# A change to a kernel

A Trainium2 kernel in raw Bass. Each change is traced through the code before it is run; then its result is given, and at the end why.

## The inputs

The reference program's inputs, by name, type and shape:

~~~text
L0_attn_x: float32 [8, 512, 128]
L0_attn_Wq: float32 [128, 128]
L0_attn_bq: float32 [128]
L0_attn_Wdown: float32 [128, 32]
L0_attn_bdown: float32 [32]
L0_attn_Wup: float32 [32, 256]
L0_attn_bup: float32 [256]
L0_attn_Wout: float32 [128, 128]
L0_attn_bout: float32 [128]
L0_ffn_ln1_weight: float32 [128]
L0_ffn_ln1_bias: float32 [128]
L0_ffn_ln2_weight: float32 [128]
L0_ffn_ln2_bias: float32 [128]
L0_ffn_qkv_weight: float32 [192, 128]
L0_ffn_proj_weight: float32 [128, 128]
L0_ffn_router_weight: float32 [128, 8]
L0_ffn_moe_w1: float32 [8, 128, 256]
L0_ffn_moe_w2: float32 [8, 256, 128]
~~~

## The kernel

This version passes the check below. Parts that the changes do not touch are left out, as marked.

~~~python
from contextlib import ExitStack
import numpy as np
import concourse.bass as bass
from concourse import mybir
F32 = mybir.dt.float32
BF16 = mybir.dt.bfloat16
U32 = mybir.dt.uint32
ALU = mybir.AluOpType
ACT = mybir.ActivationFunctionType
AX_X = mybir.AxisListType.X
P = 128
S, T, D = 8, 512, 128
TT = T // P
NT = S * TT
H, HD = 16, 8
LAT = 32
G, QH = 4, 4
GW = (QH + 2) * HD
QKV = G * GW
# ... lines 20 to 25 left out
SCALE = float(1.0 / np.sqrt(np.float32(HD)))
NEG = -3.0e38
CHUNK = S // 2
HELPED = 2
def build(nc, x, wq, bq, wdown, bdown, wupk, wupv, wout, bout, ln1w, ln1b, ln2w, ln2b,
          wqkv, wproj, wrouter, w1, w2, cos, sin, identf, ones1, tri, allones, rev8, ebase, dump, out):
    slots_d = nc.dram_tensor("slot_rows", (SLOTS + S * T * TOPK, D), F32, kind="Internal").ap()
    expert_d = nc.dram_tensor("expert_rows", (SLOTS, D), F32, kind="Internal").ap()
    with ExitStack() as ctx:
# ... lines 35 to 40 left out
        def room(of, at, *shape):
            n = int(np.prod(shape))
            names = [f"a{k}" for k in range(len(shape))]
            return of[:, at:at + n].rearrange(f"p ({' '.join(names)}) -> p {' '.join(names)}", **dict(zip(names, shape)))
        given = dict(identf=identf, ln1w=ln1w, ln1b=ln1b, wqkv=wqkv, wdown=wdown, bdown=bdown, wq=wq, bq=bq, ones1=ones1,
                     wupk=wupk, wupv=wupv, cos=cos, sin=sin, wproj=wproj, ln2w=ln2w, ln2b=ln2b, wrouter=wrouter,
                     wout=wout, bout=bout.partition_broadcast(P), rev8=rev8, ebase=ebase, dump=dump, tri=tri, allones=allones)
        sizes = dict(identf=[P, P], ln1w=[P, 1], ln1b=[P, 1], wqkv=[P, QKV], wdown=[P, LAT], bdown=[LAT, 1], wq=[P, D], bq=[1, D],
                     ones1=[1, P], wupk=[LAT + 1, D], wupv=[LAT + 1, D], cos=[P, TT * D], sin=[P, TT * D], wproj=[P, D],
                     ln2w=[P, 1], ln2b=[P, 1], wrouter=[P, E], wout=[P, D], bout=[P, D], rev8=[P, E], ebase=[P, E],
                     dump=[P, TOPK * NT], tri=[P, P], allones=[P, P])
        C = {n: sb("c_" + n, sizes[n], BF16 if n in ("tri", "allones") else F32) for n in given}
        xn_all = sb("xn_all", [P, S, TT, D])
        qkv_all = sb("qkv_all", [P, S, TT * QKV])
        qkv_t = qkv_all[:].rearrange("p s (a c) -> p s a c", a=TT)
        z2_all = qkv_all[:, :, 0:TT * D].rearrange("p s (a d) -> p s a d", a=TT)
        q_all = sb("q_all", [P, S, TT * D])
        k_all = sb("k_all", [P, S, TT * D])
        v_all = sb("v_all", [P, S, TT * D])
        prodA = sb("prodA", [P, 2, 2048])
        prodB = sb("prodB", [P, 2, 2048])
        score = sb("score", [P, 2, TT * H * H])
        hmax = sb("hmax", [P, 2, TT * H])
        hsum = sb("hsum", [P, 2, TT * H])
        ao = sb("ao", [P, 2, TT, D])
        stat = sb("stat", [P, NT, 6])
        mom = sb("mom", [P, 6, NT])
# ... lines 68 to 75 stand in the diff
        aoc = room(flat, 5120, 2, TT, D)
        bT = room(flat, 6144, T)
        t1 = room(flat, 6656, 2, TT * D)
        t2 = room(flat, 7680, 2, TT * D)
        t3 = room(flat, 8704, 2, TT * D)
        turned_k = ((t1[:, 1], t2[:, 1]), (t3[:, 0], t3[:, 1]))
        xe = room(flat, 0, 2, CT, D)
        xeT = room(flat, 2 * CAP, CAP)
        hT = room(flat, 3 * CAP, FH, CAP)
        ye = room(flat, 5 * CAP, 2, CT, D)
        w1_sb = room(flat, 7 * CAP, 2, FF)
        w2_sb = room(flat, 7 * CAP + 2 * FF, 2, FH, D)
        yg = room(flat, 0, 2, TT, TOPK, D)
        fb = room(flat, 2048, 2, TT, D)
        gb = room(flat, 3072, 2, TT, D)
        xr = room(flat, 4096, 2, TT, D)
        aoT = sb("aoT", [P, T])
        prodqk = prodA[:].rearrange("p l (t s q d) -> p l t s q d", t=S, s=S, q=QH)
        prodpv = prodB[:].rearrange("p l (t s q d) -> p l t s q d", t=S, s=S, q=QH)
        sc = score[:, 0, 0:2 * S * S * QH].rearrange("p (l t s q) -> p l t s q", l=2, t=S, s=S)
        sc2 = score[:, 0, 2 * S * S * QH:].rearrange("p (l t s q) -> p l t s q", l=2, t=S, s=S)
# ... lines 97 to 104 left out
        fit1 = sb("fit1", [P, NT])
        gate = sb("gate", [P, TOPK, NT])
        gate_s = sb("gate_s", [P, 2, TOPK, TT])
        mask16 = sb("mask16", [P, NT, E], BF16)
        gather_at = sb("gather_at", [P, TOPK, NT], U32)
        scatter_at = sb("scatter_at", [P, TOPK, NT], U32)
# ... lines 111 to 118 stand in the diff
            attn_ready attn_done
            xeT_ready xeT_done fc1_ready gelu_done fc2_ready ye_done
            gate_in f_step f_done silu_done gate_done res_done""".split()
        W = {n: sem(n) for n in names}
        x_in, w_in, xe_in, ye_out, gathered, tail_in, y_out = ([sem(f"{n}{i}") for i in range(2)] for n in (
            "x_in", "w_in", "xe_in", "ye_out", "gathered", "tail_in", "y_out"))
        block = ctx.enter_context(nc.Block())
        def ev(half, par):
            return 2 * half + par
        def after(half, par):
            return (half, 1) if par == 0 else (half + 1, 0)
        def wait_past(eng, name, count):
            if not isinstance(count, int) or count > 0:
                eng.wait_ge(W[name] if isinstance(name, str) else name, count)
        def staggered(eng, first, second):
            first(0, 0, False)
            first(0, 1, False)
            second(0, 0, False)
            first(1, 0, True)
            second(0, 1, False)
            with eng.Fori(1, S // 2 - 1) as half:
                for par in range(2):
                    first(*after(half, par), True)
                    second(half, par, True)
            first(S // 2 - 1, 1, True)
            second(S // 2 - 1, 0, True)
            second(S // 2 - 1, 1, True)
        def in_pairs(eng, body):
            body(0, 0, False)
            body(0, 1, False)
            with eng.Fori(1, S // 2) as half:
                for par in range(2):
                    body(half, par, True)
        n_consts = 16 * len(given)
# ... lines 153 to 166 left out
        def value_products(eng, half, par, lg):
            at = (2 * par + lg) * GW + (QH + 1) * HD
# ... lines 169 to 172 left out
        def qk_product(eng, dst, s, sp, a):
            at = slice(a * D, (a + 1) * D)
# ... lines 175 to 184 left out
        def _(sp):
            for s in range(S):
                sp.dma_start(xn_all[:, s], x[s].rearrange("(a p) d -> p a d", p=P)).then_inc(x_in[s // CHUNK], 16)
            for n, src in given.items():
                sp.dma_start(C[n][:], src).then_inc(W["consts_in"], 16)
            sp.wait_ge(W["zero_done"], 1)
            for k in range(CT):
                sp.dma_start(slots_d[k * E * P:(k + 1) * E * P, :].rearrange("(p a) d -> p a d", p=P),
                             zeros[:].broadcast_to([P, E, D])).then_inc(W["zero_out"], 16)
            def load(half, par):
                e = ev(half, par)
                sp.dma_start(w1_sb[:, par], w1[e]).then_inc(w_in[par], 16)
                sp.dma_start(w2_sb[:, par], w2[e].rearrange("(f p) d -> p f d", p=P)).then_inc(w_in[par], 16)
                sp.dma_start(xe[:, par], slots_d[bass.ds(e * CAP, CAP), :].rearrange("(a p) d -> p a d", p=P)).then_inc(xe_in[par], 16)
            def store(half, par):
                e = ev(half, par)
                sp.wait_ge(W["ye_done"], 3 * (e + 1))
                sp.dma_start(expert_d[bass.ds(e * CAP, CAP), :].rearrange("(a p) d -> p a d", p=P), ye[:, par]).then_inc(ye_out[par], 16)
# ... lines 203 to 207 left out
            with sp.Fori(0, E // 2 - 1) as half:
# ... lines 209 to 213 left out
            def residual_in(half, par):
                sp.dma_start(xr[:, par], x[ev(half, par)].rearrange("(a p) d -> p a d", p=P)).then_inc(tail_in[par], 16)
            def result_out(half, par):
                s = ev(half, par)
# ... lines 218 to 222 left out
            with sp.Fori(0, S // 2 - 1) as half:
                for par in range(2):
                    result_out(half, par)
                    residual_in(half + 1, par)
            result_out(S // 2 - 1, 0)
            result_out(S // 2 - 1, 1)
        @block.vector
        def _(dve):
            V = nc.vector
# ... lines 232 to 238 stand in the diff
                ins.then_inc(W[name], 1)
                count[name] += 1
                dve.wait_ge(W[name], count[name])
            def statistics(first, last):
                with dve.Fori(first, last) as s:
                    for a in range(TT):
                        i = V.bn_stats(stat[:, s * TT + a, :], xn_all[:, s, a, :])
                    i.then_inc(W["moments"], 1)
                count["moments"] += last - first
                dve.wait_ge(W["moments"], count["moments"])
            def deviations(first, last, row, devs):
                J = slice(first * TT, last * TT)
                even, odd = stat[:, J, 1], stat[:, J, 4]
                mean, inv, dif, sq = (mom[:, r, J] for r in (row, row + 1, 4, 5))
                V.tensor_tensor(mean, even, odd, ALU.add)
                V.tensor_tensor(dif, even, odd, ALU.subtract)
                link("moments", V.tensor_tensor(sq, stat[:, J, 2], stat[:, J, 5], ALU.add))
                V.tensor_scalar(mean, mean, 0.5, None, ALU.mult)
                link("moments", V.tensor_tensor(dif, dif, dif, ALU.mult))
                V.scalar_tensor_tensor(inv, dif, float(D // 4), sq, ALU.mult, ALU.add).then_inc(W["moments"], 1)
                count["moments"] += 1
                dve.wait_ge(W["dev_done"], devs)
                link("moments", V.reciprocal(inv, inv))
            for c in range(2):
                first, last = c * CHUNK, (c + 1) * CHUNK
                dve.wait_ge(x_in[c], 16 * CHUNK)
                statistics(first, last)
                deviations(first, last, 0, 2 * c + 1)
                with dve.Fori(first, last) as s:
                    for a in range(TT):
                        i = V.tensor_scalar(xn_all[:, s, a, :], xn_all[:, s, a, :], mom[:, 0, bass.ds(s * TT + a, 1)],
                                            mom[:, 1, bass.ds(s * TT + a, 1)], ALU.subtract, ALU.mult)
                    i.then_inc(W["norm1"], 1)
# ... lines 272 to 309 stand in the diff
                for lg in range(2):
                    dve.wait_ge(W["qk_prod"], 2 * u + lg + 1)
                    for t in range(S):
                        i = V.tensor_reduce(sc[:, lg, t, t:S, :], prodqk[:, lg, t, t:S, :, :], AX_X, ALU.add)
                    i.then_inc(W["qk_score"], 1)
                dve.wait_ge(W["qk_score"], 2 * u + 2)
                V.tensor_reduce(smax, sc.rearrange("p l t s q -> p l (s q) t"), AX_X, ALU.max).then_inc(W["s_max"], 1)
                dve.wait_ge(W["s_max"], u + 1)
                if some:
# ... lines 319 to 329 stand in the diff
                V.reciprocal(ssum, ssum).then_inc(W["s_rsum"], 1)
# ... lines 331 to 358 stand in the diff
            def third_norm(half, par, steady):
                s = ev(half, par)
                if steady:
                    dve.wait_ge(W["z2_kept"], s - 1)
                    dve.wait_ge(W["z2T_ready"], s - 1)
                for a in range(TT):
                    i = V.tensor_scalar(zb[:, par, a, :], xn_all[:, s, a, :], mom[:, 0, bass.ds(s * TT + a, 1)],
                                        mom[:, 1, bass.ds(s * TT + a, 1)], ALU.subtract, ALU.mult)
                i.then_inc(W["z2_done"], 1)
            def keep_logits(half, par, steady):
                s = ev(half, par)
                dve.wait_ge(W["logit_ready"], s + 1)
                V.tensor_copy(logit[:].rearrange("p (s a) e -> p s (a e)", a=TT)[:, s, :], bank[6 + par][:, 0:TT * E]).then_inc(W["logit_kept"], 1)
            staggered(dve, third_norm, keep_logits)
            def step(ins):
                link("route", ins)
            lg = logit[:]
# ... lines 376 to 378 left out
            for k in range(TOPK):
                step(V.tensor_reduce(best[:, k, :], lg, AX_X, ALU.max))
                step(V.tensor_tensor(tmp8[:], lg, best[:, k, :].unsqueeze(2).broadcast_to([P, NT, E]), ALU.is_equal))
                step(V.tensor_tensor(tmp8[:], tmp8[:], each(C["rev8"]), ALU.mult))
                step(V.tensor_reduce(tmp1[:], tmp8[:], AX_X, ALU.max))
                step(V.tensor_tensor(onehot[:, k], tmp8[:], full(tmp1), ALU.is_equal))
                if k == 0:
                    step(V.scalar_tensor_tensor(lg, onehot[:, 0], NEG, lg, ALU.mult, ALU.add))
            V.tensor_tensor(tmp1[:], best[:, 1, :], best[:, 0, :], ALU.subtract).then_inc(W["diff_done"], 1)
            dve.wait_ge(W["route_exp"], 1)
            step(V.tensor_scalar(tmp1[:], gate[:, 1, :], 1.0, None, ALU.add))
            step(V.reciprocal(gate[:, 0, :], tmp1[:]))
            step(V.tensor_tensor(gate[:, 1, :], gate[:, 1, :], gate[:, 0, :], ALU.mult))
            V.tensor_tensor(mask16[:], onehot[:, 0], onehot[:, 1], ALU.add).then_inc(W["mask_done"], 1)
            dve.wait_ge(W["pos_ready"], 1)
            tot = bank[1][:, 0:NT * E].rearrange("p (n e) -> p n e", e=E)
            pos = bank[0][:, 0:NT * E].rearrange("p (n e) -> p n e", e=E)
            step(V.tensor_copy(cum[:, 0], tot))
            src, sh = 0, 1
            while sh < NT:
                step(V.tensor_copy(cum[:, 1 - src, 0:sh, :], cum[:, src, 0:sh, :]))
                step(V.tensor_tensor(cum[:, 1 - src, sh:, :], cum[:, src, sh:, :], cum[:, src, 0:NT - sh, :], ALU.add))
# ... lines 401 to 419 left out
            def multiply_add(done, call, s, sp, helped, kind):
                own = TT - 1 if helped else TT
                def total(a):
# ... lines 423 to 427 left out
                    if kind == "qk":
                        return V.tensor_reduce(score[:, sp, a * H * H:(a + 1) * H * H], src.rearrange("p (m d) -> p m d", d=HD), AX_X, ALU.add)
                    return V.tensor_reduce(ao[:, sp, a, :], src.rearrange("p (m g) -> p m g", g=H), AX_X, ALU.add)
                mult = qk_product if kind == "qk" else pv_product
                if not isinstance(call, int) or call > 0:
                    dve.wait_ge(W["sum_done"], (TT - 1) * call)
                for a in range(own):
                    if a >= 2:
                        total(a - 2).then_inc(W["sum_done"], 1)
                        dve.wait_ge(W["sum_done"], (TT - 1) * call + a - 1)
                    mult(V, prodA[:, a % 2, :], s, sp, a).then_inc(W["prod_done"], 1)
                for a in range(own - 2, TT - 1):
                    total(a).then_inc(W["sum_done"], 1)
                total(TT - 1).then_inc(W["score_done" if kind == "qk" else "out_sum"], 1)
            rows = lambda v: v.rearrange("p (m g) -> p m g", g=H)
            over = lambda v: v.unsqueeze(2).broadcast_to([P, TT * H, H])
            def batch(half, par, s, done, helped, more, more_helped):
                dve.wait_ge(W["score_done"], s + 1)
                V.tensor_reduce(hmax[:, par, :], rows(score[:, par]), AX_X, ALU.max).then_inc(W["row_max"], 1)
                dve.wait_ge(W["row_max"], s + 1)
                V.tensor_tensor(rows(score[:, par]), rows(score[:, par]), over(hmax[:, par, :]), ALU.subtract).then_inc(W["row_diff"], 1)
# ... lines 449 to 453 left out
                if not isinstance(s, int) or s >= 1:
                    wait_past(dve, "attn_ready", s)
                    V.tensor_tensor(q_all[:, s - 1, :].rearrange("p (a d) -> p a d", a=TT), bank[7][:].rearrange("p (a d) -> p a d", a=TT),
                                    C["bout"][:].unsqueeze(1).broadcast_to([P, TT, D]), ALU.add).then_inc(W["attn_done"], 1)
                dve.wait_ge(W["row_exp"], s + 1)
                V.tensor_reduce(hsum[:, par, :], rows(score[:, par]), AX_X, ALU.add).then_inc(W["row_sum"], 1)
# ... lines 460 to 463 left out
                    dve.wait_ge(W["ao_ready"], s - 1)
                if more:
                    dve.wait_ge(W["score_done"], s + 2)
                multiply_add(done, 2 * s + 2 if more else 2 * S - 1, s, par, helped, "pv")
                dve.wait_ge(W["out_sum"], s + 1)
# ... lines 469 to 474 stand in the diff
            batch(0, 1, 1, 12, False, True, True)
            with dve.Fori(1, S // 2 - 1) as half:
                for par in range(2):
                    s = ev(half, par)
                    batch(half, par, s, 6 * s + 7, True, True, True)
# ... lines 480 to 482 left out
            V.tensor_tensor(q_all[:, S - 1, :].rearrange("p (a d) -> p a d", a=TT), bank[7][:].rearrange("p (a d) -> p a d", a=TT),
                            C["bout"][:].unsqueeze(1).broadcast_to([P, TT, D]), ALU.add).then_inc(W["attn_done"], 1)
            dve.wait_ge(W["attn_done"], S)
            with dve.Fori(0, S // 2) as half:
                for par in range(2):
                    s = ev(half, par)
# ... lines 489 to 491 left out
                    for a in range(TT):
                        i = V.scalar_tensor_tensor(fb[:, par, a, :], yg[:, par, a, 0, :], gate_s[:, par, 0, a:a + 1], xn_all[:, s, a, :], ALU.mult, ALU.add)
                    i.then_inc(W["f_step"], 1)
                    dve.wait_ge(W["f_step"], s + 1)
                    for a in range(TT):
                        i = V.scalar_tensor_tensor(fb[:, par, a, :], yg[:, par, a, 1, :], gate_s[:, par, 1, a:a + 1], fb[:, par, a, :], ALU.mult, ALU.add)
                    i.then_inc(W["f_done"], 1)
                    dve.wait_ge(W["silu_done"], s + 1)
                    V.tensor_tensor(gb[:, par].rearrange("p a d -> p (a d)"), gb[:, par].rearrange("p a d -> p (a d)"), q_all[:, s, :], ALU.mult).then_inc(W["gate_done"], 1)
                    dve.wait_ge(W["gate_done"], s + 1)
                    dve.wait_ge(tail_in[par], 16 * (half + 1))
                    V.tensor_tensor(xr[:, par], xr[:, par], gb[:, par], ALU.add).then_inc(W["res_done"], 1)
        @block.tensor
        def _(pe):
            M = nc.tensor
            pe.wait_ge(W["consts_in"], n_consts)
            pe.wait_ge(W["filled"], 1)
            def transposes(dst, src):
                for a in range(TT):
                    i = M.transpose(dst[:, a * P:(a + 1) * P], src[:, a, :], C["identf"][:])
                return i
            def projected(dst, src, weight, width=D, stop=True):
# ... lines 514 to 551 stand in the diff
                if steady:
                    pe.wait_ge(W["bT_done"], s - 1)
                transposes(bank[par], aoc[:, par]).then_inc(W["bT_ready"], 1)
            def project_block(half, par, steady):
                s = ev(half, par)
                pe.wait_ge(W["bT_done"], s + 1)
# ... lines 558 to 564 stand in the diff
                s = ev(half, par)
                pe.wait_ge(W["z2_done"], s + 1)
                if steady:
                    pe.wait_ge(W["x2T_done"], s - 1)
                transposes(bank[4 + par], zb[:, par]).then_inc(W["z2T_ready"], 1)
            def router(half, par, steady):
                s = ev(half, par)
                pe.wait_ge(W["x2T_done"], s + 1)
                if steady:
                    pe.wait_ge(W["logit_kept"], s - 1)
                projected(bank[6 + par], lnT[:, par, :], C["wrouter"], E).then_inc(W["logit_ready"], 1)
            staggered(pe, turn_normed, router)
            pe.wait_ge(W["mask_done"], 1)
            mask = mask16[:].rearrange("p n e -> p (n e)")
            M.matmul(bank[0][:, 0:NT * E], C["tri"][:], mask, start=True, stop=True)
            M.matmul(bank[1][:, 0:NT * E], C["allones"][:], mask, start=True, stop=True).then_inc(W["pos_ready"], 1)
            pe.wait_ge(W["index_done"], 1)
            def expert(half, par):
                e = ev(half, par)
# ... lines 584 to 586 left out
                for q in range(3):
                    for a in range(4 * q, min(4 * q + 4, CT)):
                        i = M.transpose(bank[q][:, (a % 4) * P:(a % 4 + 1) * P], xe[:, par, a, :], C["identf"][:])
                    i.then_inc(W["xeT_ready"], 1)
                wait_past(pe, "ye_done", 3 * e)
                for f in range(FH):
                    for m, (at, n) in enumerate(chunks):
                        k = 3 * f + m
                        pe.wait_ge(W["xeT_done"], 3 * e + m + 1)
                        M.matmul(bank[(3 + k) % 6][:, 0:n], w1_sb[:, par, f * P:(f + 1) * P], xeT[:, at:at + n],
                                 start=True, stop=True).then_inc(W["fc1_ready"], 1)
                pe.wait_ge(W["gelu_done"], 6 * e + 6)
                for q in range(3):
                    for a in range(4 * q, min(4 * q + 4, CT)):
                        for f in range(FH):
                            i = M.matmul(bank[3 + q][:, (a % 4) * P:(a % 4 + 1) * P], hT[:, f, a * P:(a + 1) * P],
                                         w2_sb[:, par, f, :], start=(f == 0), stop=(f == FH - 1))
                    i.then_inc(W["fc2_ready"], 1)
            def attention_out(s, par):
                pe.wait_ge(W["ao_done"], s + 1)
                wait_past(pe, "aoT_done", s)
                transposes(bank[6], ao[:, par]).then_inc(W["ao_ready"], 1)
                pe.wait_ge(W["aoT_done"], s + 1)
                wait_past(pe, "attn_done", s)
                projected(bank[7], aoT, C["wout"]).then_inc(W["attn_ready"], 1)
            fourth(pe, expert, lambda s, par: attention_out(s - 1, 1 - par))
            attention_out(S - 1, 1)
        @block.scalar
        def _(act):
            A = nc.scalar
            def deviation(first, last, row, links):
                act.wait_ge(W["moments"], links)
# ... lines 619 to 657 stand in the diff
                    act.wait_ge(W["bT_ready"], s - 1)
                A.copy(aoc[:, par].rearrange("p a (g w) -> p a g w", g=G),
                       qkv_t[:, s].rearrange("p a (g w) -> p a g w", g=G)[:, :, :, 0:QH * HD]).then_inc(W["aoc_done"], 1)
            def keep_block(half, par, steady):
                s = ev(half, par)
# ... lines 663 to 669 stand in the diff
                s = ev(half, par)
                act.wait_ge(W["z2_done"], s + 1)
                A.copy(z2_all[:, s], zb[:, par]).then_inc(W["z2_kept"], 1)
            def keep_turned(half, par, steady):
                s = ev(half, par)
                act.wait_ge(W["z2T_ready"], s + 1)
                if steady:
                    act.wait_ge(W["logit_ready"], s - 1)
                A.activation(lnT[:, par, :], bank[4 + par][:], ACT.Identity, bias=C["ln2b"][:], scale=C["ln2w"][:]).then_inc(W["x2T_done"], 1)
            act.wait_ge(W["aoc_done"], S)
            staggered(act, keep_rows, keep_turned)
            act.wait_ge(W["diff_done"], 1)
            A.activation(gate[:, 1, :], tmp1[:], ACT.Exp).then_inc(W["route_exp"], 1)
            act.wait_ge(W["index_done"], 1)
            def expert(half, par):
                e = ev(half, par)
                wait_past(act, "fc1_ready", 6 * e)
                for m, (at, n) in enumerate(chunks):
                    act.wait_ge(W["xeT_ready"], 3 * e + m + 1)
                    A.activation(xeT[:, at:at + n], bank[m][:, 0:n], ACT.Identity, bias=C["ln2b"][:], scale=C["ln2w"][:]).then_inc(W["xeT_done"], 1)
                wait_past(act, "fc2_ready", 3 * e)
                for f in range(FH):
                    for m, (at, n) in enumerate(chunks):
                        k = 3 * f + m
                        act.wait_ge(W["fc1_ready"], 6 * e + k + 1)
                        A.activation(hT[:, f, at:at + n], bank[(3 + k) % 6][:, 0:n], ACT.Gelu_apprx_tanh).then_inc(W["gelu_done"], 1)
                wait_past(act, ye_out[par], 16 * half)
                for q in range(3):
                    n = min(4, CT - 4 * q)
                    act.wait_ge(W["fc2_ready"], 3 * e + q + 1)
                    A.copy(ye[:, par, 4 * q:4 * q + n, :], bank[3 + q][:, 0:n * D].rearrange("p (a d) -> p a d", d=D)).then_inc(W["ye_done"], 1)
            def exponentials(s, par):
                act.wait_ge(W["row_diff"], s + 1)
                A.activation(score[:, par, :], score[:, par, :], ACT.Exp, scale=SCALE).then_inc(W["row_exp"], 1)
            def keep_attention(s):
                act.wait_ge(W["ao_ready"], s + 1)
                wait_past(act, "attn_ready", s)
                A.copy(aoT[:], bank[6][:]).then_inc(W["aoT_done"], 1)
# ... lines 708 to 713 left out
            def silu(half, par, steady):
                s = ev(half, par)
                act.wait_ge(W["f_done"], s + 1)
                if steady:
                    act.wait_ge(W["gate_done"], s - 1)
                A.activation(gb[:, par], fb[:, par], ACT.Silu).then_inc(W["silu_done"], 1)
            in_pairs(act, silu)
        @block.gpsimd
        def _(pool):
# ... lines 723 to 739 stand in the diff
                    at = (2 * par + lg) * GW
                    if not isinstance(u, int) or u > 0:
                        pool.wait_ge(W["qk_score"], 2 * u - 1 + lg)
                    for t in range(S):
                        i = Q.tensor_tensor(prodqk[:, lg, t, t:S], qkv_t[:, t:S, half, at:at + QH * HD].rearrange("p s (q d) -> p s q d", d=HD),
                                            qkv_t[:, t, half, at + QH * HD:at + (QH + 1) * HD].unsqueeze(1).unsqueeze(1)
                                            .broadcast_to([P, S - t, QH, HD]), ALU.mult)
# ... lines 747 to 752 stand in the diff
            pool.wait_ge(W["filled"], 1)
            key_products(0, 0)
            key_products(0, 1)
            own_values(0, 0)
            with pool.Fori(1, S // 2) as half:
                key_products(half, 0)
                own_values(half - 1, 1)
# ... lines 760 to 765 stand in the diff
            def help_values(s, par):
# ... lines 767 to 773 stand in the diff
            pool.wait_ge(W["index_done"], 1)
            pool.wait_ge(W["z2_kept"], S)
            for k in range(TOPK):
                for n in range(NT):
                    Q.indirect_dma_start(slots_d, bass.IndirectOffsetOnAxis(ap=scatter_at[:, k, n:n + 1], axis=0),
                                         z2_all[:, n // TT, n % TT, :], None).then_inc(W["scattered"], 16)
            help_scores(HELPED, 0)
            with pool.Fori(1, S // 2 - 1) as half:
                for par in range(2):
                    help_scores(ev(half, par) + 1, 1 - par)
                    help_values(ev(half, par), par)
# ... lines 785 to 789 left out
            for s in range(S):
                if s >= 2:
                    pool.wait_ge(W["f_done"], s - 1)
                for a in range(TT):
                    for k in range(TOPK):
                        n = s * TT + a
                        Q.indirect_dma_start(yg[:, s % 2, a, k, :], None, expert_d,
                                             bass.IndirectOffsetOnAxis(ap=gather_at[:, k, n:n + 1], axis=0)).then_inc(gathered[s % 2], 16)
def kernel(L0_attn_x, L0_attn_Wq, L0_attn_bq, L0_attn_Wdown, L0_attn_bdown, L0_attn_Wup, L0_attn_bup, L0_attn_Wout,
# ... lines 799 to 803 left out
    wup = np.concatenate([np.asarray(L0_attn_Wup), np.asarray(L0_attn_bup)[None]]).reshape(LAT + 1, H, 2, HD)
    col = lambda v: np.asarray(v).reshape(-1, 1)
    own = np.ascontiguousarray
    freq = (1.0 / 10000.0 ** (np.arange(0, HD, 2, dtype=np.float32) / np.float32(HD))).astype(np.float32)
    angle = (np.arange(T, dtype=np.float32)[:, None] * freq).reshape(TT, P, 1, 1, HD // 2).transpose(1, 0, 2, 3, 4)
    table = lambda first, second: own(np.broadcast_to(np.concatenate([first, second], 3), (P, TT, H, 2, HD // 2)), np.float32).reshape(P, TT * D)
    bf16 = ml_dtypes.bfloat16
    token = np.arange(NT)[None, None, :] * P + np.arange(P)[:, None, None]
    arrays = dict(
        x=np.asarray(L0_attn_x), wq=np.asarray(L0_attn_Wq), bq=np.asarray(L0_attn_bq)[None], wdown=np.asarray(L0_attn_Wdown),
        bdown=col(L0_attn_bdown), wupk=own(wup[:, :, 0].reshape(LAT + 1, D)), wupv=own(wup[:, :, 1].transpose(0, 2, 1)).reshape(LAT + 1, D),
        wout=np.asarray(L0_attn_Wout), bout=np.asarray(L0_attn_bout),
        ln1w=col(L0_ffn_ln1_weight), ln1b=col(L0_ffn_ln1_bias), ln2w=col(L0_ffn_ln2_weight), ln2b=col(L0_ffn_ln2_bias),
        wqkv=own(np.asarray(L0_ffn_qkv_weight).T), wproj=own(np.asarray(L0_ffn_proj_weight).T),
        wrouter=np.asarray(L0_ffn_router_weight), w1=np.asarray(L0_ffn_moe_w1), w2=np.asarray(L0_ffn_moe_w2),
        cos=table(np.cos(angle), np.cos(angle)), sin=table(-np.sin(angle), np.sin(angle)),
        identf=np.eye(P, dtype=np.float32), ones1=np.ones((1, P), np.float32),
# ... lines 821 to 831 left out
~~~

## The check

Each version is built for the chip and then run in the instruction-level simulator with its race detector on. The run must end, and the outputs must be finite and agree with the reference within bounds. A version can fail by a data race, a semaphore race, a deadlock, NaN or inf, wrong values, a read of memory that it has not written, or a refusal by the build. The simulator fills memory that was never written with NaN and refuses most reads of bytes that still belong to an earlier tile. The race detector takes semaphore waits and drains, with what follows from them, as order. Queue order serves between TensorE's matmuls and transposes, except in the row-tile case below; on another engine it does not order a compute instruction's write after an earlier compute instruction's read, whatever the distance. It also counts as data races, when nothing orders them, two engines on one PSUM bank and 32-partition quadrant, reads included; two matmuls from different row tiles of one tiling mode into one bank and quadrant; and two Pool instructions in which different Q7 cores both read or both write the same 16 partitions, the cores being counted from each operand's start partition. A wait on an engine's compute instruction covers its earlier compute instructions. Most reads of SBUF or PSUM bytes last written under another tensor's name are refused, padding included.

## Change 1, to the kernel above

~~~diff
--- before.py
+++ after.py
@@ -68,8 +68,8 @@
         eps = sb("eps", [P, 1])
         zeros = sb("zeros", [P, 1, D])
         flat = sb("flat", [P, 8 * CAP])
+        zb = room(flat, 0, CHUNK, TT, D)
         xnb = room(flat, 0, 2, TT, D)
-        zb = room(flat, 1024, 2, TT, D)
         xnT = room(flat, 2048, 2, T)
         lnT = room(flat, 3072, 2, T)
         latT = room(flat, 4096, 2, T)
@@ -111,8 +111,8 @@
         bank = [ps(f"bank{i}", [P, T]) for i in range(8)]
         names = """consts_in filled
             moments norm1 norm2 dev_done xnb_done zb_done xnT_ready xnT_done zT_ready lnT_done lat_ready lat_done
-            bqkv_ready bqkv_done q_ready q_read k_ready k_done v_ready v_done rope_q rope_k roped_k
-            qk_prod qk_score s_max s_diff s_exp s_sum s_rsum s_prob pv_own pv_prod pv_sum
+            bqkv_ready bqkv_done q_ready q_read k_ready k_done v_ready v_done q_done rope_q rope_k roped_k
+            qk_prod qk_score s_max s_diff s_exp s_sum s_rsum s_prob pv_own pv_prod pv_ready block_kept
             aoc_done bT_ready bT_done proj_ready h1_done z2_done z2_kept z2T_ready x2T_done logit_ready logit_kept
             route diff_done route_exp mask_done pos_ready index_done zero_done zero_out scattered
             prod_done sum_done help_qk help_pv score_done row_max row_diff row_exp row_sum row_inv out_sum ao_done ao_ready aoT_done
@@ -232,7 +232,6 @@
             V.memset(zeros[:], 0.0).then_inc(W["zero_done"], 1)
             V.memset(eps[:], EPS)
             V.memset(latT[LAT:LAT + 1], 1.0)
-            V.memset(prodB[:], 0.0)
             V.memset(sc, NEG).then_inc(W["filled"], 1)
             count = {"moments": 0, "route": 0}
             def link(name, ins):
@@ -272,38 +271,14 @@
                 dve.wait_ge(W["norm1"], last)
                 statistics(first, last)
                 deviations(first, last, 2, 2 * c + 2)
-            def second_norm(half, par, steady):
-                s = ev(half, par)
-                if steady:
-                    dve.wait_ge(W["zT_ready"], s - 1)
-                for a in range(TT):
-                    i = V.tensor_scalar(zb[:, par, a, :], xn_all[:, s, a, :], mom[:, 2, bass.ds(s * TT + a, 1)],
-                                        mom[:, 3, bass.ds(s * TT + a, 1)], ALU.subtract, ALU.mult)
-                i.then_inc(W["zb_done"], 1)
+                for s in range(first, last):
+                    if s >= CHUNK:
+                        dve.wait_ge(W["zT_ready"], s - CHUNK + 1)
+                    for a in range(TT):
+                        i = V.tensor_scalar(zb[:, s % CHUNK, a, :], xn_all[:, s, a, :], mom[:, 2, s * TT + a:s * TT + a + 1],
+                                            mom[:, 3, s * TT + a:s * TT + a + 1], ALU.subtract, ALU.mult)
+                    i.then_inc(W["zb_done"], 1)
             halves = lambda v: v.rearrange("p (m two f) -> p m two f", two=2, f=HD // 2)
-            def keep_projections(half, par, steady):
-                s = ev(half, par)
-                dve.wait_ge(W["bqkv_ready"], s + 1)
-                for k in range(2):
-                    i = V.tensor_copy(qkv_t[:, s, 2 * k:2 * k + 2, :], bank[2 + k][:, 0:2 * QKV].rearrange("p (a c) -> p a c", a=2))
-                i.then_inc(W["bqkv_done"], 1)
-                dve.wait_ge(W["q_ready"], s + 1)
-                wait_past(dve, "rope_q", s)
-                V.tensor_tensor(t1[:, 0], bank[5][:], C["cos"][:], ALU.mult)
-                V.tensor_tensor(halves(t2[:, 0])[:, :, 0, :], halves(bank[5][:])[:, :, 1, :], halves(C["sin"][:])[:, :, 0, :], ALU.mult)
-                V.tensor_tensor(halves(t2[:, 0])[:, :, 1, :], halves(bank[5][:])[:, :, 0, :], halves(C["sin"][:])[:, :, 1, :],
-                                ALU.mult).then_inc(W["q_read"], 1)
-                dve.wait_ge(W["q_read"], s + 1)
-                V.tensor_tensor(q_all[:, s, :], t1[:, 0], t2[:, 0], ALU.add).then_inc(W["rope_q"], 1)
-                if steady or par:
-                    rotated(half if par else half - 1, 1 - par)
-            def rotated(half, par):
-                s = ev(half, par)
-                dve.wait_ge(W["rope_k"], s + 1)
-                V.tensor_tensor(k_all[:, s, :], turned_k[par][0], turned_k[par][1], ALU.add).then_inc(W["roped_k"], 1)
-            dve.wait_ge(W["consts_in"], n_consts)
-            staggered(dve, second_norm, keep_projections)
-            rotated(S // 2 - 1, 1)
             def unit(half, par, steady):
                 u = ev(half, par)
                 some = steady or par
@@ -319,11 +294,6 @@
                     wait_past(dve, "pv_prod", u)
                 V.tensor_tensor(sc2.rearrange("p l t s q -> p l t (s q)"), sc.rearrange("p l t s q -> p l t (s q)"),
                                 smax.unsqueeze(2).broadcast_to([P, 2, S, S * QH]), ALU.subtract).then_inc(W["s_diff"], 1)
-                if some:
-                    if par:
-                        block_output(half, 0)
-                    else:
-                        block_output(half - 1, 1)
                 dve.wait_ge(W["s_exp"], u + 1)
                 V.tensor_reduce(ssum, sc2.rearrange("p l t s q -> p l (s q) t"), AX_X, ALU.add).then_inc(W["s_sum"], 1)
                 dve.wait_ge(W["s_sum"], u + 1)
@@ -331,28 +301,35 @@
                 dve.wait_ge(W["s_rsum"], u + 1)
                 V.tensor_tensor(sc2.rearrange("p l t s q -> p l t (s q)"), sc2.rearrange("p l t s q -> p l t (s q)"),
                                 ssum.unsqueeze(2).broadcast_to([P, 2, S, S * QH]), ALU.mult).then_inc(W["s_prob"], 1)
+                if some:
+                    dve.wait_ge(W["pv_ready"], u)
                 dve.wait_ge(W["s_prob"], u + 1)
                 value_products(V, half, par, 0).then_inc(W["pv_own"], 1)
-            def block_output(half, par):
-                u = ev(half, par)
-                dve.wait_ge(W["pv_own"], u + 1)
-                dve.wait_ge(W["pv_prod"], u + 1)
-                for lg in range(2):
-                    at = (2 * par + lg) * GW
-                    i = V.tensor_reduce(qkv_t[:, :, half, at:at + QH * HD], prodpv[:, lg].rearrange("p t s q d -> p s (q d) t"),
-                                        AX_X, ALU.add)
-                i.then_inc(W["pv_sum"], 1)
             in_pairs(dve, unit)
-            block_output(S // 2 - 1, 1)
-            with dve.Fori(0, S // 2) as half:
-                for par in range(2):
-                    s = ev(half, par)
-                    dve.wait_ge(W["proj_ready"], s + 1)
-                    V.tensor_tensor(xn_all[:, s], bank[2 + par][:].rearrange("p (a d) -> p a d", a=TT), xn_all[:, s], ALU.add).then_inc(W["h1_done"], 1)
-                    dve.wait_ge(W["h1_done"], s + 1)
-                    for a in range(TT):
-                        i = V.bn_stats(stat[:, s * TT + a, :], xn_all[:, s, a, :])
-                    i.then_inc(W["moments"], 1)
+            def rotated(half, par):
+                s = ev(half, par)
+                dve.wait_ge(W["rope_k"], s + 1)
+                V.tensor_tensor(k_all[:, s, :], turned_k[par][0], turned_k[par][1], ALU.add).then_inc(W["roped_k"], 1)
+            def residual(half, par, steady):
+                s = ev(half, par)
+                q = q_all[:, s, :]
+                if steady or par:
+                    dve.wait_ge(W["rope_q"], s)
+                V.tensor_tensor(t1[:, 0], q, C["cos"][:], ALU.mult)
+                V.tensor_tensor(halves(t2[:, 0])[:, :, 0, :], halves(q)[:, :, 1, :], halves(C["sin"][:])[:, :, 0, :], ALU.mult)
+                V.tensor_tensor(halves(t2[:, 0])[:, :, 1, :], halves(q)[:, :, 0, :], halves(C["sin"][:])[:, :, 1, :],
+                                ALU.mult).then_inc(W["q_read"], 1)
+                dve.wait_ge(W["proj_ready"], s + 1)
+                V.tensor_tensor(xn_all[:, s], bank[2 + par][:].rearrange("p (a d) -> p a d", a=TT), xn_all[:, s], ALU.add).then_inc(W["h1_done"], 1)
+                dve.wait_ge(W["q_read"], s + 1)
+                V.tensor_tensor(q, t1[:, 0], t2[:, 0], ALU.add).then_inc(W["rope_q"], 1)
+                dve.wait_ge(W["h1_done"], s + 1)
+                for a in range(TT):
+                    i = V.bn_stats(stat[:, s * TT + a, :], xn_all[:, s, a, :])
+                i.then_inc(W["moments"], 1)
+                rotated(half, par)
+            dve.wait_ge(W["q_done"], S)
+            in_pairs(dve, residual)
             count["moments"] += S
             dve.wait_ge(W["moments"], count["moments"])
             deviations(0, S, 0, 5)
@@ -469,6 +446,7 @@
                 o = ao[:, par].rearrange("p a (h d) -> p (a h) d", d=HD)
                 V.tensor_tensor(o, o, hsum[:, par, :].unsqueeze(2).broadcast_to([P, TT * H, HD]), ALU.mult).then_inc(W["ao_done"], 1)
             dve.wait_ge(W["roped_k"], S)
+            dve.wait_ge(W["rope_q"], S)
             dve.wait_ge(W["v_done"], S)
             multiply_add(0, 0, 0, 0, False, "qk")
             batch(0, 0, 0, 4, False, True, False)
@@ -514,38 +492,69 @@
                 for a in range(TT):
                     i = M.matmul(dst[:, a * width:(a + 1) * width], src[:, a * P:(a + 1) * P], weight[:], start=True, stop=stop)
                 return i
-            def turn(half, par, steady):
+            def turn(s):
+                pe.wait_ge(W["zb_done"], s + 1)
+                if s >= 2:
+                    pe.wait_ge(W["lnT_done"], s - 1)
+                transposes(bank[s % 2], zb[:, s % CHUNK]).then_inc(W["zT_ready"], 1)
+            def block_qkv(s):
+                pe.wait_ge(W["lnT_done"], s + 1)
+                if s >= 2:
+                    pe.wait_ge(W["bqkv_done"], s - 1)
+                for a in range(TT):
+                    i = M.matmul(bank[2 + 2 * (s % 2) + a // 2][:, (a % 2) * QKV:(a % 2 + 1) * QKV], lnT[:, s % 2, a * P:(a + 1) * P],
+                                 C["wqkv"][:], start=True, stop=True)
+                i.then_inc(W["bqkv_ready"], 1)
+            turn(0)
+            for s in range(S):
+                if s + 1 < S:
+                    turn(s + 1)
+                block_qkv(s)
+            def turn_branch(half, par, steady):
                 s = ev(half, par)
                 pe.wait_ge(W["xnb_done"], s + 1)
-                wait_past(pe, "xnT_done", s)
+                if steady or par:
+                    pe.wait_ge(W["xnT_done"], s)
                 transposes(bank[0], xnb[:, par]).then_inc(W["xnT_ready"], 1)
-                pe.wait_ge(W["zb_done"], s + 1)
-                wait_past(pe, "lnT_done", s)
-                transposes(bank[1], zb[:, par]).then_inc(W["zT_ready"], 1)
-            def project(half, par, steady):
-                s = ev(half, par)
+            def project_branch(half, par, steady):
+                s = ev(half, par)
+                later = steady or par
                 pe.wait_ge(W["xnT_done"], s + 1)
-                wait_past(pe, "lat_done", s)
+                if later:
+                    pe.wait_ge(W["lat_done"], s)
                 M.matmul(bank[4][0:LAT, :], C["wdown"][:], xnT[:, par, :], start=True, stop=True).then_inc(W["lat_ready"], 1)
-                wait_past(pe, "q_read", s)
+                if later:
+                    pe.wait_ge(W["q_done"], s)
                 for a in range(TT):
                     dst = bank[5][:, a * D:(a + 1) * D]
                     M.matmul(dst, xnT[:, par, a * P:(a + 1) * P], C["wq"][:], start=True, stop=False)
                     i = M.matmul(dst, C["ones1"][:], C["bq"][:], start=False, stop=True)
                 i.then_inc(W["q_ready"], 1)
-                pe.wait_ge(W["lnT_done"], s + 1)
-                wait_past(pe, "bqkv_done", s)
-                for a in range(TT):
-                    i = M.matmul(bank[2 + a // 2][:, (a % 2) * QKV:(a % 2 + 1) * QKV], lnT[:, par, a * P:(a + 1) * P], C["wqkv"][:], start=True, stop=True)
-                i.then_inc(W["bqkv_ready"], 1)
                 pe.wait_ge(W["lat_done"], s + 1)
-                wait_past(pe, "k_done", s)
+                if later:
+                    pe.wait_ge(W["k_done"], s)
                 projected(bank[6], latT[0:LAT + 1, par, :], C["wupk"]).then_inc(W["k_ready"], 1)
-                wait_past(pe, "v_done", s)
+                if later:
+                    pe.wait_ge(W["v_done"], s)
                 projected(bank[7], latT[0:LAT + 1, par, :], C["wupv"]).then_inc(W["v_ready"], 1)
-            staggered(pe, turn, project)
+            def value_sums(half, par):
+                u = ev(half, par)
+                pe.wait_ge(W["pv_own"], u + 1)
+                pe.wait_ge(W["pv_prod"], u + 1)
+                wait_past(pe, "block_kept", u)
+                total = bank[1][:].rearrange("p (l s w) -> p l s w", l=2, s=S)
+                for t in range(S):
+                    i = M.matmul(total[:, :, t:S, :], C["identf"][:], prodpv[:, :, t, t:S].rearrange("p l s q d -> p l s (q d)"),
+                                 start=(t == 0), stop=(t == S - 1))
+                i.then_inc(W["pv_ready"], 1)
+            def second_stage(half, par, steady):
+                turn_branch(half, par, steady)
+                if steady or par:
+                    value_sums(half if par else half - 1, 1 - par)
+                project_branch(half, par, steady)
             pe.wait_ge(W["bqkv_done"], S)
-            pe.wait_ge(W["xnT_done"], S)
+            in_pairs(pe, second_stage)
+            value_sums(S // 2 - 1, 1)
             def turn_block(half, par, steady):
                 s = ev(half, par)
                 pe.wait_ge(W["aoc_done"], s + 1)
@@ -558,7 +567,10 @@
                 if steady:
                     pe.wait_ge(W["h1_done"], s - 1)
                 projected(bank[2 + par], bT, C["wproj"]).then_inc(W["proj_ready"], 1)
+            pe.wait_ge(W["xnT_done"], S)
+            pe.wait_ge(W["block_kept"], S)
             staggered(pe, turn_block, project_block)
+            pe.wait_ge(W["q_done"], S)
             pe.wait_ge(W["v_done"], S)
             pe.wait_ge(W["k_done"], S)
             def turn_normed(half, par, steady):
@@ -619,39 +631,64 @@
                 v = mom[:, row + 1, first * TT:last * TT]
                 A.activation(v, v, ACT.Sqrt, bias=eps[:], scale=1.0 / D).then_inc(W["dev_done"], 1)
             act.wait_ge(W["filled"], 1)
-            n = 0
-            for c in range(2):
-                for row in (0, 2):
-                    deviation(c * CHUNK, (c + 1) * CHUNK, row, n + CHUNK + 3)
-                    n += CHUNK + 4
+            def root(c, row):
+                deviation(c * CHUNK, (c + 1) * CHUNK, row, (2 * c + row // 2) * (CHUNK + 4) + CHUNK + 3)
+            def keep_block_qkv(s):
+                if s >= 2:
+                    act.wait_ge(W["bqkv_ready"], s - 1)
+                act.wait_ge(W["zT_ready"], s + 1)
+                A.activation(lnT[:, s % 2, :], bank[s % 2][:], ACT.Identity, bias=C["ln1b"][:], scale=C["ln1w"][:]).then_inc(W["lnT_done"], 1)
+                if s:
+                    keep_qkv(s - 1)
+            def keep_qkv(s):
+                act.wait_ge(W["bqkv_ready"], s + 1)
+                for k in range(2):
+                    i = A.copy(qkv_t[:, s, 2 * k:2 * k + 2, :], bank[2 + 2 * (s % 2) + k][:, 0:2 * QKV].rearrange("p (a c) -> p a c", a=2))
+                i.then_inc(W["bqkv_done"], 1)
+            root(0, 0)
+            root(0, 2)
+            root(1, 0)
             act.wait_ge(W["consts_in"], n_consts)
-            def copy_normed(half, par, steady):
+            for s in range(CHUNK):
+                keep_block_qkv(s)
+            root(1, 2)
+            for s in range(CHUNK, S):
+                keep_block_qkv(s)
+            keep_qkv(S - 1)
+            n = 4 * (CHUNK + 4)
+            def second_stage(half, par, steady):
                 s = ev(half, par)
                 if steady:
                     act.wait_ge(W["xnT_ready"], s - 1)
                 A.copy(xnb[:, par], xn_all[:, s]).then_inc(W["xnb_done"], 1)
-            def keep(half, par, steady):
-                s = ev(half, par)
+                act.wait_ge(W["s_diff"], s + 1)
+                A.activation(sc2, sc2, ACT.Exp, scale=SCALE).then_inc(W["s_exp"], 1)
                 if steady:
                     act.wait_ge(W["q_ready"], s - 1)
                 act.wait_ge(W["xnT_ready"], s + 1)
                 A.copy(xnT[:, par, :], bank[0][:]).then_inc(W["xnT_done"], 1)
                 if steady:
-                    act.wait_ge(W["bqkv_ready"], s - 1)
                     act.wait_ge(W["v_ready"], s - 1)
-                act.wait_ge(W["zT_ready"], s + 1)
-                A.activation(lnT[:, par, :], bank[1][:], ACT.Identity, bias=C["ln1b"][:], scale=C["ln1w"][:]).then_inc(W["lnT_done"], 1)
+                if steady or par:
+                    keep_sums(half if par else half - 1, 1 - par)
                 act.wait_ge(W["lat_ready"], s + 1)
                 A.activation(latT[0:LAT, par, :], bank[4][0:LAT, :], ACT.Identity, bias=C["bdown"][:]).then_inc(W["lat_done"], 1)
+                act.wait_ge(W["q_ready"], s + 1)
+                A.copy(q_all[:, s, :], bank[5][:]).then_inc(W["q_done"], 1)
                 act.wait_ge(W["k_ready"], s + 1)
                 A.copy(k_all[:, s, :], bank[6][:]).then_inc(W["k_done"], 1)
                 act.wait_ge(W["v_ready"], s + 1)
                 A.copy(v_all[:, s, :], bank[7][:]).then_inc(W["v_done"], 1)
-            act.wait_ge(W["norm1"], S)
-            staggered(act, copy_normed, keep)
-            with act.Fori(0, S) as u:
-                act.wait_ge(W["s_diff"], u + 1)
-                A.activation(sc2, sc2, ACT.Exp, scale=SCALE).then_inc(W["s_exp"], 1)
+            def keep_sums(half, par):
+                u = ev(half, par)
+                at = 2 * par * GW
+                act.wait_ge(W["pv_ready"], u + 1)
+                A.copy(qkv_t[:, :, half, at:at + 2 * GW].rearrange("p s (l w) -> p l s w", l=2)[:, :, :, 0:QH * HD],
+                       bank[1][:].rearrange("p (l s w) -> p l s w", l=2, s=S)).then_inc(W["block_kept"], 1)
+            act.wait_ge(W["zb_done"], S)
+            act.wait_ge(W["zT_ready"], S)
+            in_pairs(act, second_stage)
+            keep_sums(S // 2 - 1, 1)
             def copy_block(half, par, steady):
                 s = ev(half, par)
                 if steady:
@@ -663,7 +700,7 @@
                 act.wait_ge(W["bT_ready"], s + 1)
                 wait_past(act, "proj_ready", s)
                 A.copy(bT, bank[par][:]).then_inc(W["bT_done"], 1)
-            act.wait_ge(W["pv_sum"], S)
+            act.wait_ge(W["block_kept"], S)
             staggered(act, copy_block, keep_block)
             deviation(0, S, 0, n + S + 3)
             def keep_rows(half, par, steady):
@@ -723,17 +760,6 @@
             Q = nc.gpsimd
             halves = lambda v: v.rearrange("p (m two f) -> p m two f", two=2, f=HD // 2)
             pool.wait_ge(W["consts_in"], n_consts)
-            def rotate(half, par, steady):
-                s = ev(half, par)
-                k, (with_cos, with_sin) = k_all[:, s, :], turned_k[par]
-                if steady:
-                    pool.wait_ge(W["roped_k"], s - 1)
-                pool.wait_ge(W["k_done"], s + 1)
-                Q.tensor_tensor(with_cos, k, C["cos"][:], ALU.mult)
-                Q.tensor_tensor(halves(with_sin)[:, :, 0, :], halves(k)[:, :, 1, :], halves(C["sin"][:])[:, :, 0, :], ALU.mult)
-                Q.tensor_tensor(halves(with_sin)[:, :, 1, :], halves(k)[:, :, 0, :], halves(C["sin"][:])[:, :, 1, :],
-                                ALU.mult).then_inc(W["rope_k"], 1)
-            in_pairs(pool, rotate)
             def key_products(half, par):
                 u = ev(half, par)
                 for lg in range(2):
@@ -747,6 +773,7 @@
                     i.then_inc(W["qk_prod"], 1)
             def own_values(half, par):
                 u = ev(half, par)
+                wait_past(pool, "pv_ready", u)
                 pool.wait_ge(W["s_prob"], u + 1)
                 value_products(Q, half, par, 1).then_inc(W["pv_prod"], 1)
             pool.wait_ge(W["bqkv_done"], S)
@@ -760,6 +787,17 @@
                 key_products(half, 1)
                 own_values(half, 0)
             own_values(S // 2 - 1, 1)
+            def rotate(half, par, steady):
+                s = ev(half, par)
+                k, (with_cos, with_sin) = k_all[:, s, :], turned_k[par]
+                if steady:
+                    pool.wait_ge(W["roped_k"], s - 1)
+                pool.wait_ge(W["k_done"], s + 1)
+                Q.tensor_tensor(with_cos, k, C["cos"][:], ALU.mult)
+                Q.tensor_tensor(halves(with_sin)[:, :, 0, :], halves(k)[:, :, 1, :], halves(C["sin"][:])[:, :, 0, :], ALU.mult)
+                Q.tensor_tensor(halves(with_sin)[:, :, 1, :], halves(k)[:, :, 0, :], halves(C["sin"][:])[:, :, 1, :],
+                                ALU.mult).then_inc(W["rope_k"], 1)
+            in_pairs(pool, rotate)
             def help_scores(s, par):
                 wait_past(pool, "score_done", s)
                 qk_product(Q, prodB[:, 0, :], s, par, TT - 1).then_inc(W["help_qk"], 1)
@@ -767,7 +805,8 @@
                 pool.wait_ge(W["row_exp"], s + 1)
                 wait_past(pool, "out_sum", s)
                 pv_product(Q, prodB[:, 1, :], s, par, TT - 1).then_inc(W["help_pv"], 1)
-            pool.wait_ge(W["pv_sum"], S)
+            pool.wait_ge(W["pv_ready"], S)
+            pool.wait_ge(W["roped_k"], S)
             pool.wait_ge(W["rope_q"], S)
             pool.wait_ge(W["v_done"], S)
             pool.wait_ge(W["zero_out"], 16 * CT)
~~~

### Trace

1. The hunks in order.
 - `zb` becomes `room(flat, 0, CHUNK, TT, D)`, flat 0..2048, over `xnb` at 0..1024.
 - Names: `pv_sum` goes; `q_done`, `pv_ready`, `block_kept` come.
 - `V.memset(prodB[:], 0.0)` goes.
 - DVE: second norm moves into the chunk loop; `keep_projections`, `block_output` and the `consts_in` wait go; `residual` takes in the rope; `rope_q` wait added.
 - PE: unrolled `turn`/`block_qkv` on banks 0-5, then `second_stage` with `value_sums` on bank 1; new waits before the block projection.
 - ACT: `root`, `keep_block_qkv`, `keep_qkv`, then `second_stage` and `keep_sums`.
 - Pool: `rotate` moves behind the units; `own_values` waits `pv_ready`; final waits change.

2. Layout. `zb` takes 4*4*128 = 2048 floats and ends where `xnT` begins, so nothing grows. `xnb` writes on ACT follow `act.wait_ge(W["zb_done"], S)` and `zT_ready` S, so all transposes of `zb` have ended. Does `third_norm`, writing flat 0..1024, meet late `xnb` readers? DVE waited `q_done` S; ACT's last `q_done` follows `xnT_ready` 8. Closed.

3. Counts of `moments`. One `statistics` gives 4, `deviations` two links, one increment, one link: 8 per call. `root(c,row)` waits 7, 15, 23, 31: each is just after `inv` is written. Then n = 32 and the last `deviation` waits 32+8+3 = 43; DVE adds 8 in `residual`, then 41, 42, 43. Exact. `dev_done` targets 1, 2, 3, 4, 5 match five calls.

4. Does stage one deadlock, since ACT runs `root(1,2)` only after four rows? DVE finishes `zb` 0..3 in chunk 0 with no wait on PE. PE issues turn 0, 1, block 0, turn 2, block 1, turn 3, block 2, turn 4. ACT at s=3 needs `zT_ready` 4 and, in `keep_qkv(2)`, `bqkv_ready` 3, which block 2 gives before turn 4. Then `root(1,2)` frees DVE. For s=4 DVE waits `zT_ready` 1, slot 0 of `zb`; for s=7 it waits 4. PE turn 4 gets `zb_done` 5. It runs through.

5. Stage one banks. Turn s uses bank s%2 after `lnT_done` s-1, so row s-2 is read. Block s uses banks 2,3 or 4,5, 384 columns each, after `bqkv_done` s-1. `lnT[:, s%2]` is rewritten after `bqkv_ready` s-1. At s=7: turn waits 6, block waits 6. All four pairings hold.

6. Stage two on PE and ACT, s=0: ACT copies `xnb`, waits `s_diff` 1, exp, `xnT_ready` 1, copies; PE projects. s=1: `xnb_done` 2 comes before ACT waits `s_diff` 2, so PE transposes, then `value_sums(0)` needs `pv_own` 1 and `pv_prod` 1. DVE unit 1 needs `pv_prod` 1 before `s_diff` 2, and waits `pv_ready` 1 only after `s_prob`. Pool `own_values` 0 needs `s_prob` 1. No cycle. s=4: `value_sums(3)` waits `block_kept` 3, given by ACT in trip 3. After s=7, `value_sums(7)` waits `block_kept` 7 and `keep_sums(7)` waits `pv_ready` 8. It ends.

7. Buffers in stage two. `xnT[:, par]` is rewritten after `q_ready` s-1, behind both of its readers. `latT[:, par]` is rewritten after `v_ready` s-1, the last reader. Banks 0, 4, 5, 6, 7 are rewritten after `xnT_done`, `lat_done`, `q_done`, `k_done`, `v_done` at s. Banks 4 and 5, used by odd rows before, are freed by `pe.wait_ge(W["bqkv_done"], S)`. DVE touches no PSUM in the units.

8. `value_sums`. `total` is [P,2,8,32], 512 fp32 columns, one bank. t=0 with start covers all 512; t=1 adds 448 columns, t=7 adds 64. The Trainium skill's PSUM page says the first matmul clears the bank's bits and sets those of its columns, and later ones add; one group is open in bank 1. lhsT is `identf`, K=128, so the product is the source itself. ACT reads after the last increment, and TensorE matmuls complete in order.

9. With `prodB` no longer zeroed, does PE read unwritten bytes? The moving operand is `prodpv[:, :, t, t:S]`, only s>=t. The body of `value_products` is left out; its causal range matches `prodqk[:, lg, t, t:S]`, and the old zero fill served the old full reduction over t. The unseen lines stop a complete proof; nothing printed contradicts it. `prodB` is later refilled by the help products.

10. Rewrites of `prodpv`: DVE waits `pv_ready` u, Pool `wait_past(pool, "pv_ready", u)`, so unit u-1 has been read. Is `sc2` overwritten by `s_diff` u while DVE's own value products u-1 read it? `dve.wait_ge(W["s_max"], u + 1)` lies after them on the engine and covers them; Pool's reads are covered by `pv_prod` u.

11. `keep_sums` writes [P,2,8,32] into the query columns at `2*par*GW`, groups of 48 wide. Key and value columns stay. The queries of unit u were read before `qk_prod`, ahead of `pv_ready` u+1. Shapes agree with the bank view. Other units use other columns or another `half`.

12. Lost DVE `consts_in` wait: `cos` and `sin` are first read in `residual` after `q_done` S, whose ACT producer had waited `n_consts`. Order follows. ACT's old `norm1` wait is replaced by `zb_done` S, a later DVE instruction.

13. `residual`. At s, `rope_q` s frees `t1[:,0]` and `t2[:,0]`; `q_read` s+1 covers the three reads before q is overwritten in place. `h1_done` s+1 precedes `bn_stats`. ACT's `xn_all` reads ended before `q_done` S. `rotated` waits `rope_k` s+1; Pool's slot for s+2 waits `roped_k` s+1. Those four k buffers are separate from the q ones. PE rewrites bank 2+par after `h1_done` s-1.

14. Later users of shared memory. Bank 0/1 for `turn_block` waits `xnT_done` and `block_kept` S. `turn_normed` takes bank 4 and 5 after `q_done` and `v_done` S; `lat_done` precedes them on ACT. `score` is rewritten by DVE after `proj_ready`, which follows `block_kept` 8 and hence `pv_prod` 8. Pool's help on `prodB` waits `pv_ready` S, and its rotated inputs wait `roped_k` and `rope_q` S. `z2_all` over `qkv_all` follows `aoc_done` S.

15. The later `t3` region may lie under weight loads. The SP waits before the first `load` are left out; each load also fetches `slots_d`, filled only after routing, but those waits cannot be checked. No printed line uses the removed `pv_sum`.

16. Nothing found fails. The riskiest new access is PE's read of `prodpv` with rewrites by two engines, closed by `dve.wait_ge(W["pv_ready"], u)` and Pool's matching wait; the rest of the doubt is the hidden extent of `value_products` and the hidden SP waits. The forecast is a pass.

Verdict before the run: it passes the check (chance of passing: 87 in 100).

### Result

The version passed the check.

## Why change 1 passed

A near version failed with a data race:

~~~text
RaceCondition: Single-core race (core 0)
WRITE(prodB) without proper synchronization with prior op READ(prodB) which is PE instruction #90, but this WRITE is only synchronized with PE instructions through #85.
Prior Instruction I-2228 :  PE Matmult wait:S[pv_prod]>=1 out=[dt.float32@bank1_set:[[512, 128], [1, 512]]] in=[dt.float32@prodB_set:[[4096, 128], [2048, 2], [1, 256]], dt.float32@c_identf_set:[[128, 128], [1, 128]]] start_tensor_calc=True stop_tensor_calc=False tile_size=(128, 128) tile_position=(0, 0) 
[cut]
~~~

From that version to this one:

~~~diff
--- before.py
+++ after.py
@@ -774,4 +774,5 @@
             def own_values(half, par):
                 u = ev(half, par)
+                wait_past(pool, "pv_ready", u)
                 pool.wait_ge(W["s_prob"], u + 1)
                 value_products(Q, half, par, 1).then_inc(W["pv_prod"], 1)
~~~

The easiest place to break is `prodB`. DVE writes one part of it and Pool another, and PE now reads both in `value_sums`.

Pool's `own_values(u)` otherwise waits only for `s_prob` u+1. DVE takes `dve.wait_ge(W["pv_ready"], u)` after issuing that `s_prob` increment, so `s_prob` u+1 carries only `pv_ready` u-1. It leaves the PE sums of unit u-1 unordered against Pool's new products.

In this version `wait_past(pool, "pv_ready", u)` stands before Pool's write. The increment is on the last of the eight matmuls of unit u-1, so all eight reads are covered.

The near version lacks only that line. Its message names a write of `prodB` against PE #90, a matmul waiting `pv_prod` >= 1 with 2 by 256 moving elements. That is t=0 of unit 0, since 8*32 = 256. The writer is not named; likely it is Pool's product of unit 1, known to follow PE only through #85.

The deciding rule is in the check's terms and the message: a write after another engine's read needs a semaphore path. DVE's share has its own wait. No cycle arises: unit u-1's sums wait for that unit's products and `block_kept` u-1, and the `turn_branch` of row u that stands before them on PE needs `xnb_done` u+1, which ACT gives before it waits for `s_diff` u+1, and `xnT_done` u from ACT's trip before.

On a chip. No chip run of this version is shown, and a pass in the simulator leaves that open.

The trace in hindsight. The forecast was right. Step 10 decided it: it names `wait_past(pool, "pv_ready", u)` as what frees `prodpv` for Pool, and step 6 shows that the waits form no cycle. Step 10 did not show why `s_prob` alone falls short, which the near run brings out.



Step 9 rested on the left-out body of `value_products` for the range written; the pass, with NaN in unwritten memory, settles that for the simulator. Step 15 left the hidden SP waits open; the pass settles them there too.

To carry over. When a reduction moves to another engine, check that each writer of the product buffer waits for the new reader's completion, and whether a semaphore from the other writer was incremented before that writer's own wait on the reader.
